# A change to a kernel

A Trainium2 kernel in Tile for eight cores. Each change is traced through the code before it is run; then its result is given, and at the end why.

## The inputs

From the reference program:

~~~python
kernel_name = 'mk_decoder_postln_d1_seqx_r4_80c8ec'
~~~

The reference program's inputs, by name, type and shape, before any split over the cores:

~~~text
x: bfloat16 [2, 512, 1024]
ctx_4096: bfloat16 [2, 1024, 1024]
L0_attn_Wq: bfloat16 [1024, 32, 32]
L0_attn_bq: bfloat16 [32, 32]
L0_attn_Wk: bfloat16 [1024, 32, 8]
L0_attn_bk: bfloat16 [32, 8]
L0_attn_Wv: bfloat16 [1024, 32, 8]
L0_attn_bv: bfloat16 [32, 8]
L0_xattn_x1_scale: bfloat16 [1]
L0_xattn_x1_zp: bfloat16 [1]
L0_xattn_x2_scale: bfloat16 [1]
L0_xattn_x2_zp: bfloat16 [1]
L0_ffn_gate_w: bfloat16 [1024, 8]
L0_ffn_up_w: bfloat16 [1024, 2048]
L0_ffn_down_w: bfloat16 [2048, 1024]
L0_ffn_fc1_w: bfloat16 [1024, 512]
L0_ffn_fc2_w: bfloat16 [512, 1024]
L0_ffn_expert_w: bfloat16 [512, 512]
L0_ffn_ln_gamma: bfloat16 [1024]
L0_ffn_ln_beta: bfloat16 [1024]
~~~

## The kernel

This version passes the check below.

~~~python
import concourse.bass as bass
import concourse.tile as tile
from concourse import mybir
from concourse.libnrt import PhysicalAddress, get_dma_mask_from_physical, logical_to_physical_core_id
from concourse.masks import make_identity
BF = mybir.dt.bfloat16
F32 = mybir.dt.float32
F16 = mybir.dt.float16
ACT = mybir.ActivationFunctionType
ALU = mybir.AluOpType
AX = mybir.AxisListType
EPS = 1e-5
def input_shard_spec():
    return {
        "x": ("core_a", ("core_b", "hbm"), None),
        "ctx_4096": ("core_a", ("core_b", "hbm"), None),
        "L0_attn_Wq": (("core_b", "hbm"), None, None),
    }
def chip(arm):
    rank = arm.logical % 8
    phys = [logical_to_physical_core_id(arm.logical - rank + r, arm.node_id_4, trn_type="TRN2") for r in range(8)]
    return rank, arm.pa.phys, phys
def send(cc, arm, dst, src, sem, done=None):
    rank, me, phys = chip(arm)
    total = 0
    for r in [rank // 4 * 4 + (rank + i) % 4 for i in (1, 2, 3)]:
        pa = PhysicalAddress.from_phys(phys[r])
        mask = get_dma_mask_from_physical(me, phys[r])
        cc.remote_dma(dst, src, remote_sem=sem, local_sem=done, pid=pa.pnc, routing_id=pa.rid, dma_engine_mask=mask)
        total += bin(mask).count("1")
    return total
def kernel(tc: tile.TileContext, ins: dict, outs: list) -> None:
    nc = tc.nc
    pid = nc.partition_id()
    with (
        nc.allow_low_precision("bf16 activations"),
        tc.sbuf_pool(name="w", bufs=1) as wp,
        tc.sbuf_pool(name="p", bufs=2) as pp,
        tc.psum_pool(name="ps", bufs=1) as ps,
    ):
        gath = wp.tile([128, 8, 1024], BF, name="gath")
        wqs = wp.tile([128, 8, 256], BF, name="wqs")
        c16 = wp.tile([128, 8, 1026], F16, name="c16")
        order = (1, 2, 4, 6, 5, 3, 7)
        o_d = outs[0].rearrange("b s n -> (b s) n")
        with tc.collective(replica_groups=[list(range(8))], shared_outs=[gath[:], wqs[:], c16[:]], sems=10) as cc:
            with tc.manual_schedule():
                fin = body(tc, nc, cc, ins, wp, pp, ps, wqs, c16)
            for arm in tc.SwitchCoreId([mybir.EngineType.Pool], n=256):
                rank = arm.logical % 8
                if rank == 0:
                    for r in order:
                        src = logical_to_physical_core_id(arm.logical + r, arm.node_id_4, trn_type="TRN2")
                        mask = get_dma_mask_from_physical(src, arm.pa.phys)
                        cc.wait_inc(cc.sems[r - 1], bin(mask).count("1"), acquire=[gath[:, r, :]])
                else:
                    dst = PhysicalAddress.from_phys(logical_to_physical_core_id(arm.logical - rank, arm.node_id_4, trn_type="TRN2"))
                    mask = get_dma_mask_from_physical(arm.pa.phys, dst.phys)
                    cc.remote_dma(gath[:, rank, :], fin[:], remote_sem=cc.sems[rank - 1], pid=dst.pnc, routing_id=dst.rid, dma_engine_mask=mask)
        with tc.If(pid == 0):
            nc.sync.dma_start(out=o_d[0:128, :], in_=fin[:])
            for r in order:
                nc.sync.dma_start(out=o_d[128 * r:128 * r + 128, :], in_=gath[:, r, :])
def body(tc, nc, cc, ins, wp, pp, ps, wqs, c16):
    pe, dve, act, pool, sp = nc.tensor, nc.vector, nc.scalar, nc.gpsimd, nc.sync
    def W(shape, dt, name):
        return wp.tile(shape, dt, name=name)
    def small(n, name, dt=F32):
        return wp.tile([128, n], dt, name=name)
    def bank(tag, shape=(128, 512), dt=F32, name=None):
        return ps.tile(list(shape), dt, name=name or "ps_" + tag, tag=tag, bufs={"A": 2, "S": 2, "M": 2}.get(tag, 1))
    xs = W([128, 1024], BF, "xs")
    wq = W([128, 2, 1024], BF, "wq")
    wq_mine = [W([128, 256], BF, "wq_mine%d" % i) for i in range(2)]
    wk = W([128, 8, 256], BF, "wk")
    wv = W([128, 8, 256], BF, "wv")
    cx = W([128, 2, 1024], BF, "cx")
    cq = W([128, 2, 1026], F16, "cq")
    fc1 = W([128, 8, 512], BF, "fc1")
    gate = W([128, 8, 8], BF, "gate")
    up = W([128, 8, 2048], BF, "up")
    ew = W([128, 4, 512], BF, "ew")
    down = W([128, 16, 1024], BF, "down")
    fc2 = W([128, 4, 1024], BF, "fc2")
    rows = W([128, 1536], BF, "rows")
    sc = W([128, 4], BF, "sc")
    warm = W([128, 128], BF, "warm")
    ident = W([128, 128], BF, "ident")
    make_identity(nc, ident[:])
    dve.memset(warm[:], 0.0)
    row0 = W([128, 128], BF, "row0")
    dve.memset(row0[:], 0.0)
    dve.memset(row0[0:1, :], 1.0)
    dve.memset(rows[:, 0:1536], 0.0)
    ident16 = W([128, 128], F16, "ident16")
    ones32 = W([128, 128], F32, "ones32")
    pool.memset(ones32[:], 1.0)
    eps = W([128, 1], F32, "eps")
    dve.memset(eps[:], EPS)
    dve.tensor_copy(ident16[:], ident[:])
    act.preload_act_table_set("natural_log_exp_and_others")
    def row(name, at, n):
        src = ins[name]
        src = src.rearrange("(o d) h -> o (d h)", o=1) if len(src.shape) == 2 else src.rearrange("(o n) -> o n", o=1)
        sp.dma_start(out=rows[0:1, at:at + n], in_=src)
    kt = lambda w: w.rearrange("(k p) n -> p k n", p=128)
    kv = lambda w: w.rearrange("(k p) d g -> p k (d g)", p=128)
    for i in range(2):
        sp.dma_start(out=wq[:, i, :], in_=kv(ins["L0_attn_Wq"])[:, i, :])
    sp.dma_start(out=xs[:], in_=ins["x"][0])
    row("L0_attn_bk", 1024, 256)
    sp.dma_start(out=wk[:], in_=kv(ins["L0_attn_Wk"]))
    row("L0_attn_bq", 0, 1024)
    for i, n in enumerate(("L0_xattn_x1_scale", "L0_xattn_x1_zp", "L0_xattn_x2_scale", "L0_xattn_x2_zp")):
        sp.dma_start(out=sc[:, i:i + 1], in_=ins[n][:].partition_broadcast(128))
    junk = bank("A", name="junk")
    for _ in range(20):
        pe.matmul(junk[:, 0:128], lhsT=warm[:], rhs=warm[:], start=True, stop=True)
    for i, n in enumerate((256, 128)):
        wq4 = wq[:, i, :].rearrange("p (c r) -> p c r", r=4)
        wsum = bank("S", (128, n), name="wsum")
        for r in range(4):
            pe.matmul(wsum[:], lhsT=ident[:], rhs=wq4[:, 0:n, r], start=(r == 0), stop=(r == 3))
        act.copy(wq_mine[i][:, 0:n], wsum[:])
    dve.tensor_reduce(wq_mine[1][:, 128:256], wq4[:, 128:256, :], axis=AX.X, op=ALU.add)
    dve.memset(wv[0:1, 0, 0:1], 0.0)
    sp.dma_start(out=wv[:], in_=kv(ins["L0_attn_Wv"]))
    row("L0_attn_bv", 1280, 256)
    sp.dma_start(out=cx[:], in_=kt(ins["ctx_4096"][0]))
    sp.dma_start(out=fc1[:], in_=kt(ins["L0_ffn_fc1_w"]))
    sp.dma_start(out=gate[:], in_=kt(ins["L0_ffn_gate_w"]))
    up_d = kt(ins["L0_ffn_up_w"])
    sp.dma_start(out=up[:, :, 0:512], in_=up_d[:, :, 0:512])
    for arm in tc.SwitchCoreId([mybir.EngineType.Pool], n=256):
        rank = arm.logical % 8
        for i in range(2):
            slot = wqs[:, 2 * (rank % 4) + i, :]
            n = send(cc, arm, slot, wq_mine[i][:], cc.sems[7], cc.sems[9])
            pool.tensor_copy(slot, wq_mine[i][:])
            cc.wait_inc(cc.sems[9], n, acquire_for_writing=[wq_mine[i][:]])
    cc.wait_inc(cc.sems[7], 96, acquire=[wqs[:]])
    def filler(n, tile_):
        for _ in range(n):
            pe.matmul(tile_, lhsT=warm[:], rhs=warm[:], start=True, stop=True)
    def transposed(src, dt, idn, name, evac):
        t = W([128, 8, 128], dt, "t_" + name)
        for h in range(2):
            tp = bank("TV"[h], (128, 4, 128), dt, "tp_" + name)
            for k in range(4):
                pe.transpose(tp[:, k, :], src[:, 512 * h + 128 * k:512 * h + 128 * k + 128], idn[:])
            evac(h, t[:, 4 * h:4 * h + 4, :], tp[:])
        return t
    def copy2(h, o, i):
        if h == 0:
            dve.tensor_copy(o, i)
        else:
            act.copy(o, i)
    xT = transposed(xs, BF, ident, "x", copy2)
    filler(6, junk[:, 0:128])
    k_sb = W([128, 32, 8], BF, "k_sb")
    q_sb = W([128, 32, 8], BF, "q_sb")
    v_sb = W([128, 8, 32], BF, "v_sb")
    bq4 = rows[:, 0:1024].rearrange("p (c r) -> p r c", r=4)
    def kv_proj(w, b):
        t = bank("A", (128, 256), name="kv_ps")
        for k in range(8):
            pe.matmul(t[:], lhsT=xT[:, k, :], rhs=w[:, k, :], start=(k == 0), stop=False)
        pe.matmul(t[:], lhsT=row0[:], rhs=rows[:, b:b + 256], start=False, stop=True)
        return t
    t = kv_proj(wk, 1024)
    dve.tensor_copy(k_sb[:].rearrange("p e g -> p (e g)"), t[:])
    scf = small(4, "scf")
    dve.tensor_copy(scf[:], sc[:])
    rs = small(4, "rs")
    dve.reciprocal(rs[:], scf[:])
    offs = small(4, "offs")
    dve.tensor_scalar(out=offs[:], in0=scf[:], scalar1=1024.0, scalar2=None, op0=ALU.add)
    noff = small(1, "noff")
    dve.tensor_scalar(out=noff[:], in0=offs[:, 1:2], scalar1=-1.0, scalar2=None, op0=ALU.mult)
    s12 = small(1, "s12")
    dve.tensor_tensor(out=s12[:], in0=scf[:, 0:1], in1=scf[:, 2:3], op=ALU.mult)
    rs12 = small(1, "rs12")
    dve.tensor_tensor(out=rs12[:], in0=rs[:, 0:1], in1=rs[:, 2:3], op=ALU.mult)
    s12sq = small(1, "s12sq")
    dve.tensor_tensor(out=s12sq[:], in0=s12[:], in1=s12[:], op=ALU.mult)
    lnrs = small(1, "lnrs")
    act.activation(lnrs[:], rs[:, 0:1], ACT.Ln)
    lo = small(1, "lo")
    dve.scalar_tensor_tensor(out=lo[:], in0=scf[:, 3:4], scalar=-1.0, in1=scf[:, 2:3], op0=ALU.mult, op1=ALU.mult)
    hi = small(1, "hi")
    dve.scalar_tensor_tensor(out=hi[:], in0=scf[:, 2:3], scalar=255.0, in1=lo[:], op0=ALU.mult, op1=ALU.add)
    q_ps = [bank("A", (128, 64), name="q_ps"), bank("S", (128, 192), name="q_ps")]
    parts = [slice(0, 64), slice(64, 256)]
    for i in range(2):
        for r in range(4):
            pe.matmul(q_ps[i][:], lhsT=row0[:], rhs=bq4[:, r, parts[i]], start=(r == 0), stop=False)
    filler(4, junk[:, 0:128])
    for i in range(2):
        for k in range(8):
            pe.matmul(q_ps[i][:], lhsT=xT[:, k, :], rhs=wqs[:, k, parts[i]], start=False, stop=(k == 7))
        act.copy(q_sb[:].rearrange("p d g -> p (d g)")[:, parts[i]], q_ps[i][:])
    t = kv_proj(wv, 1280)
    act.copy(v_sb[:], t[:].rearrange("p (e g) -> p g e", g=8))
    y1 = [bank("M", name="y1") for _ in range(2)]
    DV = GV = 6
    p1s, ss, p2s, avs = {}, {}, {}, {}
    def P1(q):
        p1s[q] = p1 = pp.tile([128, 8, 32, 8], BF, name="p1", tag="p1", bufs=3)
        for eng, lo, hi in ((pool, DV, 8), (dve, 0, DV)):
            n = hi - lo
            eng.tensor_tensor(
                out=p1[:, lo:hi],
                in0=q_sb[:, 8 * q + lo:8 * q + hi, None, :].broadcast_to([128, n, 32, 8]),
                in1=k_sb[:, None, :, :].broadcast_to([128, n, 32, 8]),
                op=ALU.mult,
            )
    def S(q, mid=None):
        ss[q] = s = bank("S", (128, 8, 32), name="s")
        for g in range(8):
            if g == 4 and mid:
                mid()
            pe.matmul(s[:].rearrange("p d e -> p (d e)"), lhsT=ident[:], rhs=p1s[q][:, :, :, g].rearrange("p d e -> p (d e)"), start=(g == 0), stop=(g == 7))
    def MX(q):
        s = ss[q]
        nm = pp.tile([128, 8], BF, name="nm", tag="nm")
        dve.tensor_reduce(nm[:], s[:], axis=AX.X, op=ALU.max, negate=True)
        pe.matmul(s[:], lhsT=ident[:], rhs=nm[:, :, None].broadcast_to([128, 8, 32]), start=False, stop=True, skip_group_check=True)
    def EX(q):
        p2s[q] = p2 = pp.tile([128, 9, 8, 32], BF, name="p2", tag="p2")
        act.activation(p2[:, 8], ss[q][:], ACT.Exp, scale=float(1.0 / 32 ** 0.5))
    def P2(q, parts=1):
        p2 = p2s[q]
        w = 32 // parts
        for c in range(parts):
            es = slice(w * c, w * c + w)
            for eng, lo, hi in ((pool, GV, 8), (dve, 0, GV)):
                n = hi - lo
                eng.tensor_tensor(
                    out=p2[:, lo:hi, :, es],
                    in0=p2[:, 8:9, :, es].broadcast_to([128, n, 8, w]),
                    in1=v_sb[:, lo:hi, None, es].broadcast_to([128, n, 8, w]),
                    op=ALU.mult,
                )
    def AV(q, mid=None):
        avs[q] = av = bank("VT"[q % 2], (128, 8, 9), name="av")
        for e in range(32):
            if e == 12 and mid:
                mid()
            pe.matmul(av[:], lhsT=ident[:], rhs=p2s[q][:, :, :, e].rearrange("p g d -> p d g"), start=(e == 0), stop=(e == 31))
    ats = {}
    def AT1(q):
        av = avs[q]
        rc = pp.tile([128, 8], F32, name="rc", tag="rc")
        dve.reciprocal(rc[:], av[:, :, 8])
        ats[q] = at = pp.tile([128, 8, 8], BF, name="at", tag="at")
        dve.tensor_tensor(out=at[:], in0=av[:, :, 0:8], in1=rc[:, :, None].broadcast_to([128, 8, 8]), op=ALU.mult)
    def AT2(q):
        at = ats[q]
        h, c = q // 2, 256 * (q % 2)
        pe.matmul(
            y1[h][:, c:c + 256], lhsT=ident[:],
            rhs=at[:].rearrange("p d g -> p (d g)")[:, :, None].broadcast_to([128, 64, 4]),
            start=False, stop=True, skip_group_check=True,
        )
    csum = small(2, "csum")
    def CC(k):
        dve.tensor_scalar(out=cx[:, k, :], in0=cx[:, k, :], scalar1=lo[:], scalar2=hi[:], op0=ALU.max, op1=ALU.min)
    def CA(k):
        act.activation(cq[:, k, 0:1024], cx[:, k, :], ACT.Identity, bias=offs[:, 3:4], scale=rs[:, 2:3], accum_out=csum[:, k:k + 1])
    st1 = W([128, 3, 6], F32, "st1")
    def mx(q):
        MX(q)
        EX(q)
    P1(0)
    P1(1)
    S(0)
    for h in range(2):
        pe.matmul(y1[h][:], lhsT=ident[:], rhs=xs[:, 512 * h:512 * h + 512], start=True, stop=True)
    S(1, mid=lambda: mx(0))
    P1(2)
    MX(1)
    EX(1)
    P2(0)
    CC(0)
    CA(0)
    S(2)
    AV(0)
    P2(1)
    CC(1)
    CA(1)
    MX(2)
    EX(2)
    AT1(0)
    P1(3)
    dve.memset(cq[:, :, 1025:1026], 1.0)
    dve.tensor_scalar(out=cq[:, :, 1024], in0=csum[:], scalar1=1.0 / 1024, scalar2=offs[:, 3:4], op0=ALU.mult, op1=ALU.subtract)
    for arm in tc.SwitchCoreId([mybir.EngineType.Pool], n=256):
        rank = arm.logical % 8
        slot = c16[:, 2 * (rank % 4):2 * (rank % 4) + 2, :]
        send(cc, arm, slot, cq[:], cc.sems[8])
        pool.memset(up[0:1, 0, 512:513], 0.0)
        me = arm.pa.phys
        cc.remote_dma_fused([bass.RemoteDMATransfer(dma_engine_mask=get_dma_mask_from_physical(me, me), srcs=[cq[:]], dsts=[bass.Dst(slot)])])
    cc.wait_inc(cc.sems[8], 48, acquire=[c16[:]])
    for c in range(1, 4):
        sp.dma_start(out=up[:, :, 512 * c:512 * c + 512], in_=up_d[:, :, 512 * c:512 * c + 512])
    sp.dma_start(out=ew[:], in_=kt(ins["L0_ffn_expert_w"]))
    sp.dma_start(out=fc2[:], in_=kt(ins["L0_ffn_fc2_w"]))
    dn_d = kt(ins["L0_ffn_down_w"])
    for h in range(2):
        for c in range(2):
            sp.dma_start(out=down[:, 8 * c:8 * c + 8, 512 * h:512 * h + 512], in_=dn_d[:, 8 * c:8 * c + 8, 512 * h:512 * h + 512])
    gam = W([128, 1024], BF, "gam")
    bet = W([128, 1024], BF, "bet")
    sp.dma_start(out=bet[:], in_=ins["L0_ffn_ln_beta"][:].partition_broadcast(128))
    sp.dma_start(out=gam[:], in_=ins["L0_ffn_ln_gamma"][:].partition_broadcast(128))
    AV(1)
    P2(2)
    AT2(0)
    S(3)
    AT1(1)
    MX(3)
    EX(3)
    AV(2)
    AT2(1)
    P2(3, parts=2)
    AV(3)
    AT1(2)
    AT2(2)
    dve.bn_stats(st1[:, 0, :], y1[0][:])
    AT1(3)
    AT2(3)
    dve.bn_stats(st1[:, 1, :], y1[1][:, 0:256])
    junk = bank("A", name="junk2")
    filler(42, junk[:, 0:128])
    def ln_rstd(var, bias, name):
        l = small(1, name + "_l")
        act.activation(l[:], var, ACT.Ln, bias=bias)
        r = small(1, name + "_r")
        act.activation(r[:], l[:], ACT.Exp, scale=-0.5)
        return r
    dve.bn_stats(st1[:, 2, :], y1[1][:, 256:512])
    mv1 = small(2, "mv1")
    dve.bn_aggr(mv1[:], st1[:].rearrange("p a b -> p (a b)"))
    l1 = small(1, "l1")
    act.activation(l1[:], mv1[:, 1:2], ACT.Ln, bias=eps[:])
    qa = small(1, "qa")
    act.activation(qa[:], l1[:], ACT.Exp, scale=-0.5, bias=lnrs[:])
    qb = small(1, "qb")
    dve.scalar_tensor_tensor(out=qb[:], in0=mv1[:, 0:1], scalar=qa[:], in1=offs[:, 1:2], op0=ALU.mult, op1=ALU.subtract, reverse1=True)
    q1 = W([128, 1024], F16, "q1")
    def qclamp(cs):
        z = q1[:, cs]
        dve.tensor_scalar(out=z, in0=z, scalar1=1024.0, scalar2=1279.0, op0=ALU.max, op1=ALU.min)
    act.activation(q1[:, 512:1024], y1[1][:], ACT.Identity, bias=qb[:], scale=qa[:])
    for c in range(2):
        dve.tensor_scalar(out=q1[:, 256 * c:256 * c + 256], in0=y1[0][:, 256 * c:256 * c + 256], scalar1=qa[:], scalar2=qb[:], op0=ALU.mult, op1=ALU.add)
        qclamp(slice(256 * c, 256 * c + 256))
    qclamp(slice(512, 1024))
    def q_evac(h, o, i):
        if h == 0:
            dve.tensor_scalar(out=o, in0=i, scalar1=offs[:, 1:2], scalar2=None, op0=ALU.subtract)
        else:
            act.activation(o, i, ACT.Identity, bias=noff[:])
    q1T = transposed(q1, F16, ident16, "q1", q_evac)
    xa = small(1, "xa")
    dve.tensor_tensor(out=xa[:], in0=qa[:], in1=rs[:, 2:3], op=ALU.mult)
    xo = small(1, "xo")
    dve.tensor_scalar(out=xo[:], in0=mv1[:, 0:1], scalar1=xa[:], scalar2=-1.0, op0=ALU.mult, op1=ALU.mult)
    x1n = W([128, 1024], BF, "x1n")
    act.activation(x1n[:, 0:512], y1[0][:], ACT.Identity, bias=xo[:], scale=xa[:])
    dve.tensor_scalar(out=x1n[:, 512:1024], in0=y1[1][:], scalar1=xa[:], scalar2=xo[:], op0=ALU.mult, op1=ALU.add)
    o = [bank("S", name="o") for _ in range(2)]
    def xmm(k, h):
        hs = slice(512 * h, 512 * h + 512)
        if k < 8:
            pe.matmul(o[h][:], lhsT=q1T[:, k, :], rhs=c16[:, k, hs], start=(k == 0), stop=False)
        else:
            pe.matmul(o[h][:], lhsT=ident[:], rhs=x1n[:, hs], start=False, stop=True)
    for k in range(5):
        for h in range(2):
            xmm(k, h)
    om = bank("T", (128, 2), name="om")
    for k in range(8):
        pe.matmul(om[:], lhsT=q1T[:, k, :], rhs=c16[:, k, 1024:1026], start=(k == 0), stop=(k == 7))
    for h in range(2):
        for k in (5, 6, 7, 8):
            xmm(k, h)
    oms = small(2, "oms")
    dve.tensor_scalar(out=oms[:], in0=om[:], scalar1=s12[:], scalar2=-1.0, op0=ALU.mult, op1=ALU.mult)
    nm2 = small(1, "nm2")
    dve.scalar_tensor_tensor(out=nm2[:], in0=oms[:, 1:2], scalar=offs[:, 3:4], in1=oms[:, 0:1], op0=ALU.mult, op1=ALU.add)
    x2 = W([128, 1024], BF, "x2")
    x2T = W([128, 8, 128], BF, "x2T")
    latm = [bank("A", (128, 128), name="lat0"), bank("A", (128, 128), name="lat1"), bank("M", (128, 128), name="lat2"), bank("M", (128, 128), name="lat3")]
    tps = [bank("TV"[h], (128, 4, 128), BF, "tp_x2") for h in range(2)]
    for h in range(2):
        hs = slice(512 * h, 512 * h + 512)
        if h == 0:
            act.activation(x2[:, hs], o[h][:], ACT.Identity, bias=nm2[:], scale=s12[:])
        else:
            dve.tensor_scalar(out=x2[:, hs], in0=o[h][:], scalar1=s12[:], scalar2=nm2[:], op0=ALU.mult, op1=ALU.add)
        for k in range(4):
            pe.transpose(tps[h][:, k, :], x2[:, 512 * h + 128 * k:512 * h + 128 * k + 128], ident[:])
        (act.copy if h == 0 else dve.tensor_copy)(x2T[:, 4 * h:4 * h + 4, :], tps[h][:])
    def fc1_half(h):
        for m in range(4):
            for k in range(4 * h, 4 * h + 4):
                pe.matmul(latm[m][:], lhsT=fc1[:, k, 128 * m:128 * m + 128], rhs=x2T[:, k, :], start=(k == 0), stop=(k == 7))
    for h in range(2):
        fc1_half(h)
    st2 = W([128, 2, 6], F32, "st2")
    for h in range(2):
        dve.bn_stats(st2[:, h, :], o[h][:])
    mv2 = small(2, "mv2")
    dve.bn_aggr(mv2[:], st2[:].rearrange("p a b -> p (a b)"))
    ve2 = small(1, "ve2")
    dve.tensor_scalar(out=ve2[:], in0=mv2[:, 1:2], scalar1=s12sq[:], scalar2=EPS, op0=ALU.mult, op1=ALU.add)
    eps3 = small(1, "eps3")
    dve.tensor_scalar(out=eps3[:], in0=ve2[:], scalar1=ve2[:], scalar2=EPS, op0=ALU.mult, op1=ALU.mult)
    lg = bank("T", (128, 8), name="lg")
    for k in range(8):
        pe.matmul(lg[:], lhsT=x2T[:, k, :], rhs=gate[:, k, :], start=(k == 0), stop=(k == 7))
    lat_sb = W([128, 4, 128], BF, "lat_sb")
    for m in range(4):
        act.copy(lat_sb[:, m, :], latm[m][:])
    rstd2 = ln_rstd(ve2[:], 0.0, "ln2")
    top = small(8, "top")
    dve.max(top[:], lg[:])
    rw = small(1, "rw")
    dve.tensor_tensor(out=rw[:], in0=top[:, 0:1], in1=top[:, 1:2], op=ALU.add)
    drw = W([128, 128], F32, "drw")
    dve.tensor_scalar(out=drw[:], in0=ident[:], scalar1=rw[:], scalar2=None, op0=ALU.mult)
    hT = W([128, 16, 128], BF, "hT")
    rT = W([128, 16, 128], BF, "rT")
    def up_chunk(c):
        hp = bank("S", (128, 4, 128), name="hp")
        for j in range(4):
            m = 4 * c + j
            for k in range(8):
                pe.matmul(hp[:, j, :], lhsT=up[:, k, 128 * m:128 * m + 128], rhs=x2T[:, k, :], start=(k == 0), stop=(k == 7))
        act.activation(rT[:, 4 * c:4 * c + 4, :], hp[:], ACT.Relu)
        dve.tensor_tensor(out=hT[:, 4 * c:4 * c + 4, :], in0=rT[:, 4 * c:4 * c + 4, :], in1=rT[:, 4 * c:4 * c + 4, :], op=ALU.mult)
    up_chunk(0)
    rwb = bank("A", (128, 128), name="rwb")
    pe.matmul(rwb[:], lhsT=ones32[:], rhs=drw[:], start=True, stop=True)
    rwb_sb = W([128, 128], F32, "rwb_sb")
    act.copy(rwb_sb[:], rwb[:])
    xb = W([128, 1024], BF, "xb")
    act.activation(xb[:], x2[:], ACT.Copy, scale=rstd2[:])
    up_chunk(1)
    pool.tensor_tensor(out=xb[:], in0=xb[:], in1=bet[:], op=ALU.add)
    up_chunk(2)
    eo = bank("V", (128, 4, 128), name="eo")
    for m in range(4):
        for k in range(4):
            pe.matmul(eo[:, m, :], lhsT=ew[:, k, 128 * m:128 * m + 128], rhs=lat_sb[:, k, :], start=(k == 0), stop=(k == 3))
    eT = W([128, 4, 128], BF, "eT")
    dve.tensor_tensor(out=eT[:], in0=eo[:], in1=rwb_sb[:, None, :].broadcast_to([128, 4, 128]), op=ALU.mult)
    up_chunk(3)
    nident = W([128, 128], BF, "nident")
    dve.tensor_scalar(out=nident[:], in0=ident[:], scalar1=-1.0, scalar2=None, op0=ALU.mult)
    fg = W([128, 1024], BF, "fg")
    f = [bank("M", name="f0"), bank("M", (128, 256), name="f1"), bank("A", (128, 256), name="f2")]
    cols = [slice(0, 512), slice(512, 768), slice(768, 1024)]
    st3 = W([128, 3, 6], F32, "st3")
    for i in range(3):
        for m in range(16):
            pe.matmul(f[i][:], lhsT=hT[:, m, :], rhs=down[:, m, cols[i]], start=(m == 0), stop=False)
        for k in range(4):
            pe.matmul(f[i][:], lhsT=eT[:, k, :], rhs=fc2[:, k, cols[i]], start=False, stop=(k == 3))
        dve.bn_stats(st3[:, i, :], f[i][:])
        if i < 2:
            dve.tensor_tensor(out=fg[:, cols[i]], in0=f[i][:], in1=gam[:, cols[i]], op=ALU.mult)
    mv3 = small(2, "mv3")
    dve.bn_aggr(mv3[:], st3[:].rearrange("p a b -> p (a b)"))
    dve.tensor_tensor(out=fg[:, cols[2]], in0=f[2][:], in1=gam[:, cols[2]], op=ALU.mult)
    y3 = [bank("S", name="y3a"), bank("S", (128, 256), name="y3b"), bank("V", (128, 256), name="y3c")]
    for i in range(3):
        pe.matmul(y3[i][:], lhsT=ident[:], rhs=xb[:, cols[i]], start=True, stop=False)
    rstd3 = ln_rstd(mv3[:, 1:2], eps3[:], "ln3")
    dr = W([128, 128], BF, "dr")
    dve.tensor_scalar(out=dr[:], in0=ident[:], scalar1=rstd3[:], scalar2=None, op0=ALU.mult)
    dm = W([128, 128], BF, "dm")
    dve.tensor_scalar(out=dm[:], in0=nident[:], scalar1=mv3[:, 0:1], scalar2=rstd3[:], op0=ALU.mult, op1=ALU.mult)
    st4 = W([128, 3, 6], F32, "st4")
    y3s = W([128, 512], BF, "y3s")
    for i in range(3):
        pe.matmul(y3[i][:], lhsT=dr[:], rhs=fg[:, cols[i]], start=False, stop=False)
        pe.matmul(y3[i][:], lhsT=dm[:], rhs=gam[:, cols[i]], start=False, stop=True)
        dve.bn_stats(st4[:, i, :], y3[i][:])
    act.copy(y3s[:], y3[0][:])
    mv4 = small(2, "mv4")
    dve.bn_aggr(mv4[:], st4[:].rearrange("p a b -> p (a b)"))
    rstd4 = ln_rstd(mv4[:, 1:2], eps[:], "ln4")
    nmr4 = small(1, "nmr4")
    dve.tensor_scalar(out=nmr4[:], in0=mv4[:, 0:1], scalar1=rstd4[:], scalar2=-1.0, op0=ALU.mult, op1=ALU.mult)
    fin = W([128, 1024], BF, "fin")
    act.activation(fin[:, cols[2]], y3[2][:], ACT.Identity, bias=nmr4[:], scale=rstd4[:])
    dve.tensor_scalar(out=fin[:, cols[1]], in0=y3[1][:], scalar1=mv4[:, 0:1], scalar2=rstd4[:], op0=ALU.subtract, op1=ALU.mult)
    dve.tensor_scalar(out=fin[:, cols[0]], in0=y3s[:], scalar1=mv4[:, 0:1], scalar2=rstd4[:], op0=ALU.subtract, op1=ALU.mult)
    return fin
~~~

## The check

Each version is built for the chip and then run in the instruction-level simulator with its race detector on. The run must end, and the outputs must be finite and agree with the reference within bounds. A version can fail by a data race, a semaphore race, a deadlock, NaN or inf, wrong values, a read of memory that it has not written, or a refusal by the build. The simulator fills memory that was never written with NaN and refuses most reads of bytes that still belong to an earlier tile. Tile gives a tile its slot at its first write; tiles of one tag take their slots in the order in which the code first writes them, while other ready work may be reordered; a deadlock over slots is found when the kernel is built.

## Change 1, to the kernel above

~~~diff
--- before.py
+++ after.py
@@ -10,6 +10,7 @@
 ALU = mybir.AluOpType
 AX = mybir.AxisListType
 EPS = 1e-5
+QD = (64, 192)
 def input_shard_spec():
     return {
         "x": ("core_a", ("core_b", "hbm"), None),
@@ -23,7 +24,7 @@
 def send(cc, arm, dst, src, sem, done=None):
     rank, me, phys = chip(arm)
     total = 0
-    for r in [rank // 4 * 4 + (rank + i) % 4 for i in (1, 2, 3)]:
+    for r in (rank ^ 2, rank ^ 3, rank ^ 1):
         pa = PhysicalAddress.from_phys(phys[r])
         mask = get_dma_mask_from_physical(me, phys[r])
         cc.remote_dma(dst, src, remote_sem=sem, local_sem=done, pid=pa.pnc, routing_id=pa.rid, dma_engine_mask=mask)
@@ -39,11 +40,11 @@
         tc.psum_pool(name="ps", bufs=1) as ps,
     ):
         gath = wp.tile([128, 8, 1024], BF, name="gath")
-        wqs = wp.tile([128, 8, 256], BF, name="wqs")
-        c16 = wp.tile([128, 8, 1026], F16, name="c16")
+        wqs = [wp.tile([128, 8, n], BF, name="wqs%d" % n) for n in QD]
+        c16 = [wp.tile([128, 4, 1026], F16, name="c16_%d" % i) for i in range(2)]
         order = (1, 2, 4, 6, 5, 3, 7)
         o_d = outs[0].rearrange("b s n -> (b s) n")
-        with tc.collective(replica_groups=[list(range(8))], shared_outs=[gath[:], wqs[:], c16[:]], sems=10) as cc:
+        with tc.collective(replica_groups=[list(range(8))], shared_outs=[gath[:]] + [t[:] for t in wqs + c16], sems=12) as cc:
             with tc.manual_schedule():
                 fin = body(tc, nc, cc, ins, wp, pp, ps, wqs, c16)
             for arm in tc.SwitchCoreId([mybir.EngineType.Pool], n=256):
@@ -71,7 +72,7 @@
         return ps.tile(list(shape), dt, name=name or "ps_" + tag, tag=tag, bufs={"A": 2, "S": 2, "M": 2}.get(tag, 1))
     xs = W([128, 1024], BF, "xs")
     wq = W([128, 2, 1024], BF, "wq")
-    wq_mine = [W([128, 256], BF, "wq_mine%d" % i) for i in range(2)]
+    wq_mine = [W([128, 2, n], BF, "wq_mine%d" % n) for n in QD]
     wk = W([128, 8, 256], BF, "wk")
     wv = W([128, 8, 256], BF, "wv")
     cx = W([128, 2, 1024], BF, "cx")
@@ -116,13 +117,16 @@
     junk = bank("A", name="junk")
     for _ in range(20):
         pe.matmul(junk[:, 0:128], lhsT=warm[:], rhs=warm[:], start=True, stop=True)
-    for i, n in enumerate((256, 128)):
-        wq4 = wq[:, i, :].rearrange("p (c r) -> p c r", r=4)
-        wsum = bank("S", (128, n), name="wsum")
+    wq4 = [wq[:, i, :].rearrange("p (c r) -> p c r", r=4) for i in range(2)]
+    wsum = [bank("S", (128, 2, 64), name="wsum"), bank("S", (128, 192), name="wsum")]
+    for i in range(2):
         for r in range(4):
-            pe.matmul(wsum[:], lhsT=ident[:], rhs=wq4[:, 0:n, r], start=(r == 0), stop=(r == 3))
-        act.copy(wq_mine[i][:, 0:n], wsum[:])
-    dve.tensor_reduce(wq_mine[1][:, 128:256], wq4[:, 128:256, :], axis=AX.X, op=ALU.add)
+            pe.matmul(wsum[0][:, i, :], lhsT=ident[:], rhs=wq4[i][:, 0:64, r], start=(r == 0), stop=(r == 3))
+    act.copy(wq_mine[0][:], wsum[0][:])
+    for r in range(4):
+        pe.matmul(wsum[1][:], lhsT=ident[:], rhs=wq4[1][:, 64:256, r], start=(r == 0), stop=(r == 3))
+    act.copy(wq_mine[1][:, 1, :], wsum[1][:])
+    dve.tensor_reduce(wq_mine[1][:, 0, :], wq4[0][:, 64:256, :], axis=AX.X, op=ALU.add)
     dve.memset(wv[0:1, 0, 0:1], 0.0)
     sp.dma_start(out=wv[:], in_=kv(ins["L0_attn_Wv"]))
     row("L0_attn_bv", 1280, 256)
@@ -134,11 +138,12 @@
     for arm in tc.SwitchCoreId([mybir.EngineType.Pool], n=256):
         rank = arm.logical % 8
         for i in range(2):
-            slot = wqs[:, 2 * (rank % 4) + i, :]
-            n = send(cc, arm, slot, wq_mine[i][:], cc.sems[7], cc.sems[9])
+            slot = wqs[i][:, 2 * (rank % 4):2 * (rank % 4) + 2, :]
+            n = send(cc, arm, slot, wq_mine[i][:], cc.sems[7 + i], cc.sems[9])
             pool.tensor_copy(slot, wq_mine[i][:])
             cc.wait_inc(cc.sems[9], n, acquire_for_writing=[wq_mine[i][:]])
-    cc.wait_inc(cc.sems[7], 96, acquire=[wqs[:]])
+    for i in range(2):
+        cc.wait_inc(cc.sems[7 + i], 48, acquire=[wqs[i][:]])
     def filler(n, tile_):
         for _ in range(n):
             pe.matmul(tile_, lhsT=warm[:], rhs=warm[:], start=True, stop=True)
@@ -177,6 +182,9 @@
     dve.tensor_scalar(out=offs[:], in0=scf[:], scalar1=1024.0, scalar2=None, op0=ALU.add)
     noff = small(1, "noff")
     dve.tensor_scalar(out=noff[:], in0=offs[:, 1:2], scalar1=-1.0, scalar2=None, op0=ALU.mult)
+    noff2 = small(1, "noff2")
+    dve.tensor_scalar(out=noff2[:], in0=offs[:, 3:4], scalar1=-1.0, scalar2=None, op0=ALU.mult)
+    dve.memset(cq[:, :, 1025:1026], 1.0)
     s12 = small(1, "s12")
     dve.tensor_tensor(out=s12[:], in0=scf[:, 0:1], in1=scf[:, 2:3], op=ALU.mult)
     rs12 = small(1, "rs12")
@@ -194,19 +202,21 @@
     for i in range(2):
         for r in range(4):
             pe.matmul(q_ps[i][:], lhsT=row0[:], rhs=bq4[:, r, parts[i]], start=(r == 0), stop=False)
-    filler(4, junk[:, 0:128])
     for i in range(2):
         for k in range(8):
-            pe.matmul(q_ps[i][:], lhsT=xT[:, k, :], rhs=wqs[:, k, parts[i]], start=False, stop=(k == 7))
+            pe.matmul(q_ps[i][:], lhsT=xT[:, k, :], rhs=wqs[i][:, k, :], start=False, stop=(k == 7))
         act.copy(q_sb[:].rearrange("p d g -> p (d g)")[:, parts[i]], q_ps[i][:])
     t = kv_proj(wv, 1280)
     act.copy(v_sb[:], t[:].rearrange("p (e g) -> p g e", g=8))
     y1 = [bank("M", name="y1") for _ in range(2)]
     DV = GV = 6
     p1s, ss, p2s, avs = {}, {}, {}, {}
-    def P1(q):
-        p1s[q] = p1 = pp.tile([128, 8, 32, 8], BF, name="p1", tag="p1", bufs=3)
-        for eng, lo, hi in ((pool, DV, 8), (dve, 0, DV)):
+    def P1(q, engines=(0, 1)):
+        if q not in p1s:
+            p1s[q] = pp.tile([128, 8, 32, 8], BF, name="p1", tag="p1", bufs=4)
+        p1 = p1s[q]
+        for i in engines:
+            eng, lo, hi = ((dve, 0, DV), (pool, DV, 8))[i]
             n = hi - lo
             eng.tensor_tensor(
                 out=p1[:, lo:hi],
@@ -267,7 +277,20 @@
         dve.tensor_scalar(out=cx[:, k, :], in0=cx[:, k, :], scalar1=lo[:], scalar2=hi[:], op0=ALU.max, op1=ALU.min)
     def CA(k):
         act.activation(cq[:, k, 0:1024], cx[:, k, :], ACT.Identity, bias=offs[:, 3:4], scale=rs[:, 2:3], accum_out=csum[:, k:k + 1])
+        act.activation(cq[:, k, 1024:1025], csum[:, k:k + 1], ACT.Identity, bias=noff2[:], scale=1.0 / 1024)
+    def CS(k, then=None):
+        for arm in tc.SwitchCoreId([mybir.EngineType.Pool], n=256):
+            rank, me, _ = chip(arm)
+            slot = c16[k][:, rank % 4, :]
+            send(cc, arm, slot, cq[:, k, :], cc.sems[10 + k])
+            if then:
+                then()
+            cc.remote_dma_fused([bass.RemoteDMATransfer(dma_engine_mask=get_dma_mask_from_physical(me, me), srcs=[cq[:, k, :]], dsts=[bass.Dst(slot)])])
+        cc.wait_inc(cc.sems[10 + k], 48, acquire=[c16[k][:]])
     st1 = W([128, 3, 6], F32, "st1")
+    def mx(q):
+        MX(q)
+        EX(q)
     def mx(q):
         MX(q)
         EX(q)
@@ -276,32 +299,22 @@
     S(0)
     for h in range(2):
         pe.matmul(y1[h][:], lhsT=ident[:], rhs=xs[:, 512 * h:512 * h + 512], start=True, stop=True)
+    P1(2)
     S(1, mid=lambda: mx(0))
-    P1(2)
-    MX(1)
-    EX(1)
+    CC(0)
+    P1(3, (0,))
+    CA(0)
+    S(2, mid=lambda: mx(1))
     P2(0)
-    CC(0)
-    CA(0)
-    S(2)
+    CS(0, then=lambda: pool.memset(up[0:1, 0, 512:513], 0.0))
+    CC(1)
     AV(0)
+    P1(3, (1,))
+    CA(1)
+    S(3, mid=lambda: mx(2))
     P2(1)
-    CC(1)
-    CA(1)
-    MX(2)
-    EX(2)
     AT1(0)
-    P1(3)
-    dve.memset(cq[:, :, 1025:1026], 1.0)
-    dve.tensor_scalar(out=cq[:, :, 1024], in0=csum[:], scalar1=1.0 / 1024, scalar2=offs[:, 3:4], op0=ALU.mult, op1=ALU.subtract)
-    for arm in tc.SwitchCoreId([mybir.EngineType.Pool], n=256):
-        rank = arm.logical % 8
-        slot = c16[:, 2 * (rank % 4):2 * (rank % 4) + 2, :]
-        send(cc, arm, slot, cq[:], cc.sems[8])
-        pool.memset(up[0:1, 0, 512:513], 0.0)
-        me = arm.pa.phys
-        cc.remote_dma_fused([bass.RemoteDMATransfer(dma_engine_mask=get_dma_mask_from_physical(me, me), srcs=[cq[:]], dsts=[bass.Dst(slot)])])
-    cc.wait_inc(cc.sems[8], 48, acquire=[c16[:]])
+    CS(1)
     for c in range(1, 4):
         sp.dma_start(out=up[:, :, 512 * c:512 * c + 512], in_=up_d[:, :, 512 * c:512 * c + 512])
     sp.dma_start(out=ew[:], in_=kt(ins["L0_ffn_expert_w"]))
@@ -314,14 +327,11 @@
     bet = W([128, 1024], BF, "bet")
     sp.dma_start(out=bet[:], in_=ins["L0_ffn_ln_beta"][:].partition_broadcast(128))
     sp.dma_start(out=gam[:], in_=ins["L0_ffn_ln_gamma"][:].partition_broadcast(128))
+    P2(2)
     AV(1)
-    P2(2)
     AT2(0)
-    S(3)
     AT1(1)
-    MX(3)
-    EX(3)
-    AV(2)
+    AV(2, mid=lambda: mx(3))
     AT2(1)
     P2(3, parts=2)
     AV(3)
@@ -371,21 +381,23 @@
     act.activation(x1n[:, 0:512], y1[0][:], ACT.Identity, bias=xo[:], scale=xa[:])
     dve.tensor_scalar(out=x1n[:, 512:1024], in0=y1[1][:], scalar1=xa[:], scalar2=xo[:], op0=ALU.mult, op1=ALU.add)
     o = [bank("S", name="o") for _ in range(2)]
-    def xmm(k, h):
+    ks = (0, 2, 4, 6, 1, 3, 5, 7)
+    def xmm(i, h):
         hs = slice(512 * h, 512 * h + 512)
-        if k < 8:
-            pe.matmul(o[h][:], lhsT=q1T[:, k, :], rhs=c16[:, k, hs], start=(k == 0), stop=False)
+        if i < 8:
+            k = ks[i]
+            pe.matmul(o[h][:], lhsT=q1T[:, k, :], rhs=c16[k % 2][:, k // 2, hs], start=(i == 0), stop=False)
         else:
             pe.matmul(o[h][:], lhsT=ident[:], rhs=x1n[:, hs], start=False, stop=True)
-    for k in range(5):
+    for i in range(5):
         for h in range(2):
-            xmm(k, h)
+            xmm(i, h)
     om = bank("T", (128, 2), name="om")
     for k in range(8):
-        pe.matmul(om[:], lhsT=q1T[:, k, :], rhs=c16[:, k, 1024:1026], start=(k == 0), stop=(k == 7))
+        pe.matmul(om[:], lhsT=q1T[:, k, :], rhs=c16[k % 2][:, k // 2, 1024:1026], start=(k == 0), stop=(k == 7))
     for h in range(2):
-        for k in (5, 6, 7, 8):
-            xmm(k, h)
+        for i in (5, 6, 7, 8):
+            xmm(i, h)
     oms = small(2, "oms")
     dve.tensor_scalar(out=oms[:], in0=om[:], scalar1=s12[:], scalar2=-1.0, op0=ALU.mult, op1=ALU.mult)
     nm2 = small(1, "nm2")
~~~

### Trace

1. Hunks in diff order.
 - `QD = (64, 192)` is new.
 - `send` now visits `rank ^ 2, rank ^ 3, rank ^ 1`.
 - `wqs` becomes [128,8,64] and [128,8,192]. `c16` becomes two [128,4,1026] tiles. `sems` goes from 10 to 12.
 - `wq_mine` becomes [128,2,64] and [128,2,192].
 - `wsum` uses both "S" banks, with two groups in the first.
 - Wq sends use `sems[7]` and `sems[8]`, with waits of 48 each.
 - `noff2` is new, and the memset of cq column 1025 moves up.
 - `filler(4)` is removed, and the q matmuls read `wqs[i]`.
 - `P1` takes `engines`, and tag p1 goes from `bufs=3` to `bufs=4`.
 - `CA` writes column 1024 on ScalarE. `CS(k)` sends half k with `sems[10 + k]`. `mx` is defined twice.
 - The attention loop is reordered.
 - `xmm` walks `ks` and reads `c16[k % 2][:, k // 2]`.

2. `send` peers. Rank 5 gives 7, 6, 4; rank 0 gives 2, 3, 1. XOR with 1 to 3 stays inside the group of four, so each core receives three transfers per buffer. The passing wait was 96 for two buffers of three, or 16 each. One buffer therefore brings 48, which matches `cc.wait_inc(cc.sems[7 + i], 48, ...)`.

3. Semaphore indices. The gather uses `sems[rank - 1]`, 0 to 6. Wq uses 7 and 8, local completion 9, and c16 uses 10 and 11. The highest is 11 with `sems=12`. Each remote semaphore has one wait and one set of increments, so no other increment can meet it. `sems[9]` keeps its wait after every send.

4. Wq layout. The old slot was `wqs[:, 2 * (rank % 4) + i, :]`, holding block i. The new slot spans both blocks for one column range, and `wq_mine[j][:, i, :]` must hold block i. For j=0, `wsum[0][:, i, :]` takes `wq4[i][:, 0:64, r]`. For j=1, row 1 comes from `wq4[1][:, 64:256, r]`, and row 0 from `tensor_reduce` over `wq4[0][:, 64:256, :]`. All 512 columns are written before the sends.

5. Do two groups in the bank of `wsum[0]` damage each other? The Trainium skill's PSUM page says that a start clears the written bits of the bank and not the data. Group i=0 has issued its stop matmul before group i=1 starts, and matmuls complete in order. The data in columns 0:64 survives until `act.copy`. No fault.

6. The q matmuls. `parts` is 0:64 and 64:256, and the widths match `wqs[0]` and `wqs[1]`. The A tag: `junk` is last used by `filler(6, ...)`, the k projection takes the second slot, and `q_ps[0]` takes a freed one. The S tag runs wsum0, wsum1, q_ps, s0, s1, each freed by an earlier ACT read. No slot cycle.

7. Contents of `cq`. `CA(0)` writes 0:1024 and `csum[:, 0:1]`. The second activation writes csum/1024 + `noff2`, with `noff2` = -offs[3], equal to the old subtract. Column 1025 is set by the early memset. All 1026 columns exist before `CS(0)` reads `cq[:, 0, :]`. The later `CA(1)` writes only `cq[:, 1, ...]`, disjoint from the first transfer.

8. `c16` mapping. Old block 2*(rank % 4) + k becomes `c16[k][:, rank % 4, :]`. The reader uses k%2 and k//2: block 5 reads `c16[1][:, 2, :]`, the second half of group rank 2. `ks` names every block once; start sits at i=0 and stop at i=8. The `om` sum also visits all eight. The values agree.

9. Can the engine queues deadlock in the loop? Pool order is P1(0), P1(1), P1(2), P2(0), CS(0), P1(3) tail, P2(1), CS(1), P2(2), P2(3). Each CS sends before it waits, and its send needs only `CC`/`CA`, which need nothing from a peer's later work. S(3) on TensorE waits for the P1(3) tail; nothing that CS(0) needs lies behind S(3), since `CA(0)` precedes EX(1) on ACT.

10. Slots in the loop. s2 reuses s0 after EX(0), issued in the middle of S(1). s3 reuses s1 after EX(1), in the middle of S(2). EX(2) needs the p2 slot of q=0, freed by AV(0), which stands before S(3) on TensorE. EX(3) needs AV(1), before AV(2). av2 reuses V after AT1(0), av3 reuses T after AT1(1). All point backwards, so no cycle. MX(2) and MX(3) write a different bank from the surrounding matmuls.

11. `up` ordering. The memset of `up[0:1, 0, 512:513]` runs in `CS(0)`, and the SP load of columns 512 onward overwrites it later. The duplicate `mx` merely redefines the same function.

12. Space: p1 grows by one slot of 8·32·8·2 = 4096 bytes. Large w tiles per partition:
 - gath 16384, wqs 4096, c16 16416, xs 2048, wq 4096, wq_mine 1024: 44064.
 - wk, wv, cx 12288, cq 4104, fc1 8192, gate 128, up 32768, ew 4096, down 32768, fc2 8192: 146600.
 - rows 3072, four 256-byte constants, ones32 512: 151208.
 - t_x 2048, k/q/v 1536, gam and bet 4096: 158888.
 - q1, t_q1, x1n, x2, x2T 10240, lat_sb 1024, drw 512: 170664.
 - hT and rT 8192, rwb_sb 512, xb 2048, eT 1024, nident 256, fg 2048, dr and dm 512, y3s 1024, fin 2048: 188328.

13. About 40 small tiles (sc, eps, offs, st1 and so on) add about 1.5 KB if each is padded to 32 bytes, and under 1 KB raw. Pool p: p1 4·4096 = 16384, p2 2·4608 = 9216, and nm, rc, at about 380. The total is about 215,800 padded, or over 214,300 raw. With three p1 buffers it was about 211,700.

14. Limit. The Trainium skill's SBUF page gives 224 KiB active less 16 KiB of DMA scratch, about 208 KiB, or 212,992 bytes. The earlier version fits with about 1.3 KB to spare; the new one is over by roughly 1.3 to 2.8 KB. Could slots be shared to save it? Each w tile has its own name and `bufs=1`, and the two pools are open together, so no printed line merges them. The split of wqs, c16 and wq_mine saves nothing.

15. Weighing. Data flow, semaphores, PSUM banks and queue order all close. The one open fault is `bufs=4` on p1, which would be met at build time, before any run. The remaining uncertainty is the exact usable size, which the Trainium skill gives as approximate. The forecast is a refusal by the build for lack of SBUF space.

Verdict before the run: the build refuses it (chance of passing: 31 in 100).

### Result

The version was refused by the build.

~~~text
ValueError: Not enough space for pool "p" with 25.375 kb per partition, max_allocated=0 in MemoryType.SB. There was 22.40625 kb per partition left
Pool allocated at kernel.py:50
~~~

## Trying a fix

Steps 12 to 15 found this fault. Pool "p" is 4·4096 + 2·4608 + 384 = 25984 bytes, the 25.375 kb of the message, against 22.40625 kb left. One p1 buffer fewer gives 21.375 kb; P1(3) then reuses the slot S(0) freed.

~~~diff
--- before.py
+++ after.py
@@ -214,5 +214,5 @@
     def P1(q, engines=(0, 1)):
         if q not in p1s:
-            p1s[q] = pp.tile([128, 8, 32, 8], BF, name="p1", tag="p1", bufs=4)
+            p1s[q] = pp.tile([128, 8, 32, 8], BF, name="p1", tag="p1", bufs=3)
         p1 = p1s[q]
         for i in engines:
~~~

Pool p then needs 21.375 kb and leaves 1.03125 kb spare. The new risk is a slot wait: P1(3, (0,)) waits for the last read of p1 in S(0), which stands before S(1) on TensorE and needs only P1(0), so no cycle forms. P1(0) to P1(2) still have their own slots. What remains is a fault in the split sends of cq, which the refusal could have hidden. Chance of passing: 87 in 100.

The patched version passed the check.

The run confirms that the pool fits with three p1 slots and that nothing behind the refusal fails the check; the patched version was not run on a chip. The patch cures the fault and gives up the fourth slot, so both engines' parts of `P1(3)` wait for `S(0)`. The forecast's "needs only P1(0)" is false: `S(0)` also needs `ident` and an "S" bank that `wsum[1]` used before.

## Why change 1 failed

All slots of a pool, tags and counts together, must fit in what the pools still open leave of each partition. The build's message gives this rule, and the skill's approximate limit agrees with it. Before the change these lines were protected only by their count of three. The split `c16` and `noff2` add about 64 bytes under 32-byte padding, and would still have fitted.

On a chip. The build refuses this version, so no program exists and nothing reaches a chip.

The trace in hindsight. The forecast was right. Steps 12 to 15 decided it by adding the two pools against about 208 KiB.

Step 14 is false in "over by roughly 1.3 to 2.8 KB": the shortage is 3040 bytes. Its "about 1.3 KB to spare" is also high: with three slots 1056 bytes remain, and about 1120 in the original kernel. The printed tiles, padded, come to 215872; some 160 bytes belong to nothing printed, if the limit is 212992.

Step 9 is false in "Each CS sends before it waits": `cc.wait_inc` here executes nothing and holds no engine; later accesses of `c16[k]` wait. Its "its send needs only `CC`/`CA`" leaves out the memset of column 1025, which the send also reads, and the Pool work queued before it, such as `P2(0)`. Its conclusion holds.

The message does not print the whole usable size. The patched version, with the same data flow, semaphores and engine order, passed, so the conclusions of steps 2 to 11 stood.

To carry over. When a change raises `bufs`, enlarges a tile or adds a tag in a kernel that nearly fills SBUF, add slot size times count over every tag of the pool and compare the sum with what the other open pools leave, padding included.
